# A change to a kernel

A Trainium2 kernel in Tile. Each change is traced through the code before it is run; then its result is given, and at the end why.

## The inputs

From the reference program:

~~~python
kernel_name = 'mk_recurrent_d1_jaxref_r4_dee1c3'
_drawn_inputs = setup_inputs
def setup_inputs(seed: int=0):
    np.random.seed(seed)
    _w = jnp.asarray
    def _L0_attn_setup():
        import jax, jax.numpy as jnp
        import numpy as np
        B, S, H = (4, 512, 512)
        key = jax.random.key(seed)
        k1, k2, k3 = jax.random.split(key, 3)
        xav_qkv = float(np.sqrt(6.0 / (H + 3 * H)))
        xav_out = float(np.sqrt(6.0 / (H + H)))
        return {'hidden_states': jax.random.normal(k1, (B, S, H), dtype=jnp.float32), 'w_qkv': jax.random.uniform(k2, (3 * H, H), minval=-xav_qkv, maxval=xav_qkv, dtype=jnp.float32), 'b_qkv': jnp.zeros((3 * H,), dtype=jnp.float32), 'w_out': jax.random.uniform(k3, (H, H), minval=-xav_out, maxval=xav_out, dtype=jnp.float32), 'b_out': jnp.zeros((H,), dtype=jnp.float32)}
    _L0_attn_in = _L0_attn_setup()
    def _L0_ffn_setup():
        import jax, jax.numpy as jnp
        import numpy as np
        TOP_K = 2
        EPS = 1e-06
        key = jax.random.key(seed)
        ks = jax.random.split(key, 5)
        B, S, D, E = (4, 512, 512, 8)
        sd = 1.0 / np.sqrt(D)
        return {'x': jax.random.normal(ks[0], (B, S, D), jnp.float32), 'router_w': jax.random.normal(ks[1], (D, E), jnp.float32) * sd, 'router_b': jnp.zeros((E,), jnp.float32), 'expert_w': jax.random.normal(ks[2], (E, D, D), jnp.float32) * sd, 'expert_b': jnp.zeros((E, D), jnp.float32), 'proj_w': jax.random.normal(ks[3], (D, D), jnp.float32) * sd, 'proj_b': jnp.zeros((D,), jnp.float32), 'norm_w': jnp.ones((D,), jnp.float32)}
    _L0_ffn_in = _L0_ffn_setup()
    _d = {'L0_attn_hidden_states': _L0_attn_in['hidden_states'], 'L0_attn_w_qkv': _L0_attn_in['w_qkv'], 'L0_attn_b_qkv': _L0_attn_in['b_qkv'], 'L0_attn_w_out': _L0_attn_in['w_out'], 'L0_attn_b_out': _L0_attn_in['b_out'], 'L0_ffn_router_w': _L0_ffn_in['router_w'], 'L0_ffn_router_b': _L0_ffn_in['router_b'], 'L0_ffn_expert_w': _L0_ffn_in['expert_w'], 'L0_ffn_expert_b': _L0_ffn_in['expert_b'], 'L0_ffn_proj_w': _L0_ffn_in['proj_w'], 'L0_ffn_proj_b': _L0_ffn_in['proj_b'], 'L0_ffn_norm_w': _L0_ffn_in['norm_w']}
    _x0 = _d['L0_attn_hidden_states']
    _d['L0_attn_hidden_states'] = jax.random.normal(jax.random.fold_in(jax.random.key(seed), 1), (2, 1024, 512), dtype=_x0.dtype)
    del _x0
    return _d
def setup_inputs(seed=0):
    import zlib
    import numpy as np
    out = dict(_drawn_inputs(seed))
    spreads = {'L0_attn_b_qkv': (0.0, 0.1),
     'L0_attn_b_out': (0.0, 0.1),
     'L0_ffn_router_b': (0.0, 0.446),
     'L0_ffn_expert_b': (0.0, 0.8),
     'L0_ffn_proj_b': (0.0, 0.387),
     'L0_ffn_norm_w': (1.0, 0.2)}
    factors = {}
    for name, (base, spread) in spreads.items():
        noise = np.random.default_rng([zlib.crc32(name.encode()), seed]).standard_normal(out[name].shape)
        drawn = base * np.exp(spread * noise) if base else spread * noise
        out[name] = jnp.asarray(drawn.astype(out[name].dtype))
    for name, factor in factors.items():
        out[name] = (out[name] * factor).astype(out[name].dtype)
    return out
~~~

## The kernel

This version passes the check below.

~~~python
import math
from contextlib import ExitStack
import concourse.bass as bass
import concourse.tile as tile
from concourse import mybir
from concourse.bass import ds, ts
from concourse.masks import make_identity
from concourse._compat import with_exitstack
FP = mybir.dt.float32
BF = mybir.dt.bfloat16
I32 = mybir.dt.int32
AF = mybir.ActivationFunctionType
ALU = mybir.AluOpType
AX = mybir.AxisListType
ENG = mybir.EngineType
PSUM = bass.MemoryType.PSUM
DRAM = bass.MemoryType.DRAM
P = 128
LN_EPS = 1e-5
RMS_EPS = 1e-6
LOWEST = -3.0e38
@with_exitstack
def kernel_body(
    ctx: ExitStack,
    tc: tile.TileContext,
    hidden: bass.AP,
    w_qkvT: bass.AP,
    b_qkv: bass.AP,
    w_outT: bass.AP,
    b_out: bass.AP,
    router_w: bass.AP,
    router_b: bass.AP,
    expert_w: bass.AP,
    expert_b: bass.AP,
    proj_w: bass.AP,
    proj_b: bass.AP,
    norm_w: bass.AP,
    out: bass.AP,
):
    nc = tc.nc
    B, S, H = hidden.shape
    E = router_w.shape[1]
    KC = H // P
    NTOK = B * S
    NT = NTOK // P
    ST = S // P
    G = 4
    SH = S // 512
    NS = 2 * NT + E - 1
    NSP = NS + 1
    scale = 1.0 / math.sqrt(H)
    x_d = hidden.rearrange("b (t p) h -> p (b t) h", p=P)
    out_d = out.rearrange("b (t p) h -> p (b t) h", p=P)
    const = ctx.enter_context(tc.tile_pool(name="const", bufs=1))
    keep = ctx.enter_context(tc.tile_pool(name="keep", bufs=1))
    dram = ctx.enter_context(tc.tile_pool(name="dram", bufs=1, space=DRAM))
    ps_big = ctx.enter_context(tc.tile_pool(name="ps_big", bufs=2, space=PSUM))
    ps_mm = ctx.enter_context(tc.tile_pool(name="ps_mm", bufs=4, space=PSUM))
    def pool(name, bufs=1, side="left"):
        guard = tc.tile_pool(name=name, bufs=bufs, side=side, reuse_waits="tile")
        return guard, guard.__enter__()
    def close(guard):
        guard.__exit__(None, None, None)
    free = set()
    def traced():
        return nc.cur_bb.bb.instructions
    def keep_order():
        last = {}
        for ins in traced():
            if ins.name in free:
                continue
            if ins.engine in last:
                tc.add_manual_dep(
                    ins,
                    last[ins.engine],
                    mybir.DependencyInfo(
                        mybir.DependencyClass.NoSync, mybir.DependencyReason.DATA
                    ),
                    reason="written order",
                )
            last[ins.engine] = ins.name
    pe, dve, act, gps, sp = nc.tensor, nc.vector, nc.scalar, nc.gpsimd, nc.sync
    QP = P // 4
    def spread(eng, z, rows):
        f = rows.shape[1] // 4
        for q in range(4):
            eng.dma_start(
                z[ts(q, QP)], rows[:, ts(q, f)].rearrange("(i a) f -> a i f", a=QP)
            )
    def turn(dst, z):
        dve.transpose(
            dst.rearrange("p j (i a) -> p i j a", a=QP), z.rearrange("p i (j b) -> p i j b", b=QP)
        )
    def in_turn(a):
        return a.rearrange("p (q j b) -> p j q b", q=4, b=QP)
    def own(a):
        return a.rearrange("p (j q b) -> p j q b", q=4, b=QP)
    xnT = [keep.tile([P, KC, S], FP, tag=f"xnT{b}", name=f"xnT{b}") for b in range(B)]
    vo = [keep.tile([P, ST, H], FP, tag=f"vo{b}", name=f"vo{b}") for b in range(B)]
    wqk = keep.tile([P, KC, H], FP, name="wqk")
    q0 = keep.tile([P, KC, S], FP, name="q0")
    wqkT = q0.rearrange("p c (n f) -> p (c n) f", f=H)
    xn_d = dram.tile([NTOK, H], FP, name="xn_d")
    ho_d = dram.tile([NS * P, H], FP, name="ho_d")
    raw_guard, raw = pool("raw", side="right")
    ln_guard, ln = pool("ln")
    E1 = E + 1
    HH = H // 2
    rwvo = ln.tile([P, KC, H + E1], FP, name="rwvo")
    rw = rwvo[:, :, HH : HH + E1]
    halves = ((0, HH), (HH + E1, HH))
    x = {}
    def load_x(t):
        x[t] = ln.tile([P, H], FP, tag="x", name=f"x{t}", bufs=8)
        sp.dma_start(x[t], x_d[:, t, :])
    wv_in = raw.tile([P, KC, H], FP, name="wv_in")
    wZ = [raw.tile([P, H // QP, P], FP, tag=f"wZ{i}", name=f"wZ{i}") for i in range(2)]
    wo = raw.tile([P, KC, H], FP, name="wo")
    bqkv = const.tile([P, 3, KC], FP, name="bqkv")
    bqk = const.tile([P, 2, KC], FP, name="bqk")
    for c in range(KC):
        sp.dma_start(wv_in[:, c, :], w_qkvT[ts(c, P), ts(2, H)])
    for n in range(2):
        act.dma_start(
            wo[:, :, ts(n, HH)], w_outT[:, ts(n, HH)].rearrange("(c p) h -> p c h", p=P)
        )
    act.dma_start(bqkv, b_qkv.rearrange("p (i c) -> p i c", i=3))
    act.dma_start(rw[:, :, 0:E], router_w.rearrange("(c p) e -> p c e", p=P))
    for t in range(2):
        load_x(t)
    spread(sp, wZ[0], w_qkvT[:, ts(0, H)])
    for t in range(2, 4):
        load_x(t)
    spread(sp, wZ[1], w_qkvT[:, ts(1, H)])
    for t in range(4, 8):
        load_x(t)
    ident = const.tile([P, P], FP, name="ident")
    make_identity(nc, ident)
    for q in range(4):
        for j in range(KC):
            gps.tensor_copy(bqk[ts(q, QP), :, j], bqkv[ts(j, QP), 0:2, q])
    ln_eps = const.tile([P, 1], FP, name="ln_eps")
    gps.memset(ln_eps, LN_EPS)
    rms_eps = const.tile([P, 1], FP, name="rms_eps")
    gps.memset(rms_eps, RMS_EPS)
    order = const.tile([P, E], FP, name="order")
    for e in range(E):
        gps.memset(order[:, e : e + 1], float(E - e))
    ones = const.tile([P, P], FP, name="ones")
    gps.memset(ones, 1.0)
    rb = const.tile([P, E1], FP, name="rb")
    act.dma_start(rb[:, 0:E], router_b.partition_broadcast(P))
    bo = const.tile([P, H], FP, name="bo")
    act.dma_start(bo, b_out.partition_broadcast(P))
    mv = const.tile([P, NT, 2], FP, name="mv")
    std = const.tile([P, NT], FP, name="std")
    rstd = const.tile([P, NT], FP, name="rstd")
    lg1 = const.tile([P, NT, E1], FP, name="lg1")
    lg = lg1[:, :, 0:E]
    ssq = const.tile([P, NT], FP, name="ssq")
    rms = const.tile([P, NT], FP, name="rms")
    rrms = const.tile([P, NT], FP, name="rrms")
    u = const.tile([P, KC], FP, name="u")
    csc = const.tile([P, NT], FP, name="csc")
    wgt = const.tile([P, 2, NT], FP, name="wgt")
    posi = const.tile([P, 2, NT], I32, name="posi")
    tok = const.tile([P, NSP], I32, name="tok")
    esl = const.tile([P, NSP], I32, name="esl")
    upper = const.tile([P, P], FP, name="upper")
    gps.memset(upper, 1.0)
    gps.affine_select(
        out=upper, in_=upper, pattern=[[1, P]], base=0, channel_multiplier=-1,
        compare_op=ALU.is_gt, fill=0.0,
    )
    iota = const.tile([P, P], FP, name="iota")
    gps.iota(
        iota, [[1, P]], base=0, channel_multiplier=0, allow_small_or_imprecise_dtypes=True
    )
    tpart = const.tile([P, 2, NT, 2], FP, name="tpart")
    gps.iota(
        tpart[:, :, :, 0], [[0, 2], [1, NT]], base=0, channel_multiplier=0,
        allow_small_or_imprecise_dtypes=True,
    )
    gps.iota(
        tpart[:, :, :, 1], [[0, 2], [0, NT]], base=0, channel_multiplier=1,
        allow_small_or_imprecise_dtypes=True,
    )
    carry = const.tile([P, E, NT], FP, name="carry")
    gps.memset(carry, 1.0)
    gps.memset(carry[:, :, 0:1], 0.0)
    def turn_w(dst, i):
        for r in range(KC):
            turn(dst[:, :, ts(r, P)], wZ[i][:, ts(r, 4), :])
    def weighted(w_, bias, name):
        s_ = raw.tile([P, H], FP, tag="s", name=name, bufs=3)
        for c in range(KC):
            b_ = bias[:, c : c + 1]
            if c:
                dve.scalar_tensor_tensor(s_, w_[:, c, :], b_, s_, ALU.mult, ALU.add)
            else:
                dve.tensor_scalar(s_, w_[:, c, :], b_, None, ALU.mult)
        return s_
    def columns(s_, name):
        ps = ps_mm.tile([P, 512], FP, tag="mm", name=name)
        for c in range(KC):
            pe.matmul(
                ps[:, c : c + 1], lhsT=s_[:, ts(c, P)], rhs=ones[:, 0:1], start=True, stop=True
            )
        return ps[:, 0:KC]
    def norm(g):
        gs = ts(g, 2)
        for t in (2 * g, 2 * g + 1):
            st = ln.tile([P, 6], FP, tag="bnst", name=f"bnst{t}", bufs=4)
            dve.bn_stats(st, x[t])
            dve.bn_aggr(mv[:, t, :], st)
        act.activation(
            std[:, gs], mv[:, gs, 1:2].rearrange("p t o -> p (t o)"), AF.Sqrt, bias=ln_eps
        )
        dve.reciprocal(rstd[:, gs], std[:, gs])
        for t in (2 * g, 2 * g + 1):
            xn = ln.tile([P, H], FP, tag="xn", name=f"xn{t}", bufs=3)
            dve.tensor_scalar(
                in_turn(xn), own(x[t]), mv[:, t, 0:1], rstd[:, t : t + 1],
                ALU.subtract, ALU.mult,
            )
            sp.dma_start(xn_d[ts(t, P), :], xn)
        for t in (2 * g, 2 * g + 1):
            xz[t] = ln.tile([P, 4, P], FP, tag="xz", name=f"xz{t}", bufs=4)
            spread(sp, xz[t], xn_d[ts(t, P), :])
        for t in (2 * g + 8, 2 * g + 9):
            if t < NT:
                load_x(t)
    xz = {}
    def turn_x(t):
        turn(xnT[t // ST][:, :, ts(t % ST, P)], xz.pop(t))
    wvT = raw.tile([P, KC, H], FP, name="wvT")
    for c in range(KC):
        ps = ps_mm.tile([P, 512], FP, tag="mm", name=f"wvt{c}").rearrange(
            "p (o f) -> p o f", o=KC
        )
        for oc in range(KC):
            pe.transpose(ps[:, oc, :], wv_in[:, c, ts(oc, P)], ident)
        if c % 2:
            act.copy(wvT[:, :, ts(c, P)], ps)
        else:
            dve.tensor_copy(wvT[:, :, ts(c, P)], ps)
    for n, (at_, size) in enumerate(halves):
        for hc in range(KC):
            ps = ps_mm.tile([P, 512], FP, tag="mm", name=f"pvo{hc}_{n}")
            for c in range(KC):
                pe.matmul(
                    ps[:, :size],
                    lhsT=wvT[:, c, ts(hc, P)],
                    rhs=wo[:, c, ts(n, HH)],
                    start=(c == 0),
                    stop=(c == KC - 1),
                )
            act.copy(rwvo[:, hc, at_ : at_ + size], ps[:, :size])
            if (n, hc) == (0, 0):
                norm(0)
                turn_w(wqkT[:, 0:KC], 0)
                sq_ = weighted(wqkT[:, 0:KC], bqk[:, 1], "sq")
            if (n, hc) == (1, 0):
                norm(1)
                turn_x(0)
                turn_x(1)
    dve.tensor_copy(rw[:, :, E], columns(sq_, "pw"))
    turn_w(wqkT[:, KC:], 1)
    sk_ = weighted(wqkT[:, KC:], bqk[:, 0], "sk")
    for t in range(NT):
        if t % 2 == 0 and t + 4 < NT:
            norm(t // 2 + 2)
        if t + 2 < NT:
            turn_x(t + 2)
        pv = ps_big.tile([P, 2, 512], FP, tag="big", name=f"pv{t}")
        for n, cols in enumerate((ds(0, HH + E1), ds(HH + E1, HH))):
            for c in range(KC):
                pe.matmul(
                    pv[:, n, : HH + E1 * (1 - n)],
                    lhsT=xnT[t // ST][:, c, ts(t % ST, P)],
                    rhs=rwvo[:, c, cols],
                    start=(c == 0),
                    stop=(c == KC - 1),
                )
        dst = vo[t // ST][:, t % ST, :].rearrange("p (n f) -> p n f", n=2)
        act.copy(dst, pv[:, :, 0:HH])
        if t == 0:
            bb = raw.tile([P, KC], FP, name="bb")
            dve.tensor_tensor(bb, bqkv[:, 0, :], bqkv[:, 1, :], ALU.mult)
            pbb = ps_mm.tile([P, 512], FP, tag="mm", name="pbb")
            pe.matmul(pbb[:, 0:KC], lhsT=ones, rhs=bb, start=True, stop=True)
            dve.tensor_reduce(rb[:, E:E1], pbb[:, 0:KC], AX.X, ALU.add)
        dve.tensor_tensor(lg1[:, t, :], pv[:, 0, HH : HH + E1], rb, ALU.add)
        if t == 3:
            dve.tensor_copy(u, columns(sk_, "pu"))
            vb = weighted(wo, bqkv[:, 2], "vb")
            pvb = ps_mm.tile([P, 512], FP, tag="mm", name="pvb")
        if t == 6:
            pe.matmul(pvb, lhsT=ones, rhs=vb, start=True, stop=True)
            dve.tensor_tensor(bo, pvb, bo, ALU.add)
            close(raw_guard)
            ew_guard, ewp = pool("ew", side="right")
            ew = ewp.tile([P, E, KC, H], FP, name="ew")
        if t == 12:
            for e in range(E):
                sp.dma_start(ew[:, e], expert_w[e].rearrange("(c p) f -> p c f", p=P))
    close(ln_guard)
    eb_guard, ebp = pool("eb", side="right")
    eb = ebp.tile([P, E, H], FP, name="eb")
    sp.dma_start(eb, expert_b.partition_broadcast(P))
    def queries(b, qT, oc):
        ps = ps_big.tile([P, SH, 512], FP, tag="big", name=f"pq{b}_{oc}")
        for half in range(SH):
            for c in range(KC):
                pe.matmul(
                    ps[:, half, :],
                    lhsT=wqk[:, c, ts(oc, P)],
                    rhs=xnT[b][:, c, ts(half, 512)],
                    start=(c == 0),
                    stop=(c == KC - 1),
                )
        act.activation(
            qT[:, oc, :], ps.rearrange("p a f -> p (a f)"), AF.Identity, bias=u[:, oc : oc + 1]
        )
    def product(hc):
        ps = ps_mm.tile([P, 512], FP, tag="mm", name=f"pqk{hc}")
        for c in range(KC):
            pe.matmul(
                ps,
                lhsT=wqkT[:, c, ts(hc, P)],
                rhs=wqkT[:, KC + c, :],
                start=(c == 0),
                stop=(c == KC - 1),
            )
        act.copy(wqk[:, hc, :], ps)
    rt_guard, rt = pool("rt")
    def bc(a):
        return a.unsqueeze(2).to_broadcast([P, NT, E])
    hot = rt.tile([P, 2, NT, E], FP, name="hot")
    def first_max(src, n):
        m = rt.tile([P, NT], FP, name=f"m{n}")
        dve.tensor_reduce(m, src, AX.X, ALU.max)
        key = rt.tile([P, NT, E], FP, name=f"key{n}")
        dve.tensor_tensor(key, src, bc(m), ALU.is_equal)
        dve.tensor_tensor(
            key, key, order.unsqueeze(1).to_broadcast([P, NT, E]), ALU.mult
        )
        km = rt.tile([P, NT], FP, name=f"km{n}")
        dve.tensor_reduce(km, key, AX.X, ALU.max)
        dve.tensor_tensor(hot[:, n], key, bc(km), ALU.is_equal)
        return m
    m1 = first_max(lg, 0)
    rest = rt.tile([P, NT, E], FP, name="rest")
    dve.scalar_tensor_tensor(rest, hot[:, 0], LOWEST, lg, ALU.mult, ALU.add)
    m2 = first_max(rest, 1)
    ex = rt.tile([P, NT], FP, name="ex")
    dve.tensor_tensor(ex, m2, m1, ALU.subtract)
    act.activation(ex, ex, AF.Exp)
    both = rt.tile([P, E, NT], FP, name="both")
    dve.tensor_tensor(both.rearrange("p e t -> p t e"), hot[:, 0], hot[:, 1], ALU.add)
    upto = rt.tile([P, E, NT], FP, name="upto")
    def flat(a):
        return a.rearrange("p a b -> p (a b)")
    dve.tensor_tensor_scan(flat(upto), flat(carry), flat(both), 0.0, ALU.mult, ALU.add)
    before = rt.tile([P, E, NT], FP, name="before")
    dve.tensor_tensor(before, upto, both, ALU.subtract)
    product(0)
    product(1)
    pk = ps_mm.tile([P, 512], FP, tag="mm", name="pk")
    pe.matmul(pk[:, 0:E], lhsT=ones, rhs=upto[:, :, NT - 1], start=True, stop=True)
    pr_ = ps_mm.tile([P, 512], FP, tag="mm", name="prank")
    pe.matmul(pr_[:, : E * NT], lhsT=upper, rhs=flat(both), start=True, stop=False)
    pe.matmul(pr_[:, : E * NT], lhsT=ones, rhs=flat(before), start=False, stop=True)
    cnt = rt.tile([P, E], I32, name="cnt")
    dve.tensor_scalar(cnt, pk[:, 0:E], float(P - 1), None, ALU.add)
    dve.tensor_scalar(cnt, cnt, 7, None, ALU.logical_shift_right)
    nsl = rt.tile([P, E], FP, name="nsl")
    dve.tensor_copy(nsl, cnt)
    end = rt.tile([P, E], FP, name="end")
    dve.tensor_tensor_scan(end, ones[:, 0:E], nsl, 0.0, ALU.mult, ALU.add)
    first = rt.tile([P, E], FP, name="first")
    dve.tensor_tensor(first, end, nsl, ALU.subtract)
    dve.tensor_scalar(first, first, float(P), None, ALU.mult)
    row = rt.tile([P, E, NT], FP, name="row")
    dve.tensor_tensor(
        row,
        pr_[:, : E * NT].rearrange("p (e t) -> p e t", e=E),
        first.unsqueeze(2).to_broadcast([P, E, NT]),
        ALU.add,
    )
    for n in range(2):
        dve.tensor_tensor(
            hot[:, n], hot[:, n], row.rearrange("p e t -> p t e"), ALU.mult
        )
    pos = rt.tile([P, 2, NT], FP, name="pos")
    dve.tensor_reduce(pos, hot, AX.X, ALU.add)
    dve.tensor_copy(posi, pos)
    loi = rt.tile([P, 2, NT], I32, name="loi")
    dve.tensor_scalar(loi, posi, P - 1, None, ALU.bitwise_and)
    lo = rt.tile([P, 2, NT], FP, name="lo")
    dve.tensor_copy(lo, loi)
    hi = rt.tile([P, 2, NT], FP, name="hi")
    dve.tensor_tensor(hi, pos, lo, ALU.subtract)
    dve.tensor_scalar(hi, hi, 1.0 / P, None, ALU.mult)
    tsel = rt.tile([P, 2 * NT, 2, NSP], BF, name="tsel")
    hsel = rt.tile([P, 2 * NT, NSP], BF, name="hsel")
    dve.tensor_tensor(
        hsel,
        iota[:, 0:NSP].unsqueeze(1).to_broadcast([P, 2 * NT, NSP]),
        flat(hi).unsqueeze(2).to_broadcast([P, 2 * NT, NSP]),
        ALU.is_equal,
    )
    tp = tpart.rearrange("p n t k -> p (n t) k")
    for k in range(2):
        dve.tensor_tensor(
            tsel[:, :, k, :],
            hsel,
            tp[:, :, k].unsqueeze(2).to_broadcast([P, 2 * NT, NSP]),
            ALU.mult,
        )
    product(2)
    product(3)
    queries(0, q0, 0)
    pt_ = ps_mm.tile([P, 512], FP, tag="mm", name="ptok")
    LG = 8
    for g in range(2 * NT // LG):
        lsel = rt.tile([P, LG, P], BF, tag="lsel", name=f"lsel{g}", bufs=4)
        dve.tensor_tensor(
            lsel,
            iota.unsqueeze(1).to_broadcast([P, LG, P]),
            flat(lo)[:, ts(g, LG)].unsqueeze(2).to_broadcast([P, LG, P]),
            ALU.is_equal,
        )
        for j in range(LG):
            i = g * LG + j
            pe.matmul(
                pt_[:, : 2 * NSP],
                lhsT=lsel[:, j, :],
                rhs=tsel[:, i].rearrange("p k s -> p (k s)"),
                start=(i == 0),
                stop=(i == 2 * NT - 1),
            )
    tk = rt.tile([P, 2, NSP], FP, name="tk")
    dve.tensor_copy(tk.rearrange("p k s -> p (k s)"), pt_[:, : 2 * NSP])
    dve.scalar_tensor_tensor(
        tok, tk[:, 0, :], float(P), tk[:, 1, :], ALU.mult, ALU.add
    )
    past = rt.tile([P, NSP, E], FP, name="past")
    dve.tensor_tensor(
        past,
        iota[:, 0:NSP].unsqueeze(2).to_broadcast([P, NSP, E]),
        end.unsqueeze(1).to_broadcast([P, NSP, E]),
        ALU.is_ge,
    )
    npast = rt.tile([P, NSP], FP, name="npast")
    dve.tensor_reduce(npast, past, AX.X, ALU.add)
    dve.tensor_scalar(esl, npast, float(E - 1), None, ALU.min)
    den2 = rt.tile([P, NT], FP, name="den2")
    dve.tensor_scalar(den2, ex, 1.0, None, ALU.add)
    dve.reciprocal(wgt[:, 0], den2)
    dve.tensor_tensor(wgt[:, 1], ex, wgt[:, 0], ALU.mult)
    dve.tensor_scalar(csc, lg1[:, :, E], scale, None, ALU.mult)
    close(rt_guard)
    for oc in range(1, KC):
        queries(0, q0, oc)
    mo_guard, mo = pool("mo", bufs=3)
    LR = 8
    regs, xg, xs_d, sz, gT = {}, {}, {}, {}, {}
    def expert_of(s):
        if s % LR == 0:
            n = min(LR, NS - s)
            was = len(traced())
            _, got = nc.values_load_multi_w_load_instructions(
                esl[0:1, s : s + n],
                engines=(ENG.PE, ENG.DVE),
                min_val=0,
                max_val=E - 1,
                skip_runtime_bounds_check_because="a count of comparisons, held below E",
            )
            regs.update({s + i: r for i, r in enumerate(got)})
            free.update(ins.name for ins in traced()[was:])
        return regs.pop(s)
    def gather(s):
        xg[s] = mo.tile([P, H], FP, tag="xg", name=f"xg{s}")
        gps.indirect_dma_start(
            out=xg[s],
            out_offset=None,
            in_=xn_d,
            in_offset=bass.IndirectOffsetOnAxis(ap=tok[:, s : s + 1], axis=0),
        )
    def put(s):
        xs_d[s] = dram.tile([P, H], FP, tag="xs_d", name=f"xs_d{s}", bufs=4)
        sp.dma_start(xs_d[s], xg.pop(s))
    def take(s):
        sz[s] = mo.tile([P, 4, P], FP, tag="sz", name=f"sz{s}")
        spread(sp, sz[s], xs_d.pop(s))
    def turn_s(s):
        gT[s] = mo.tile([P, KC, P], FP, tag="gT", name=f"gT{s}", bufs=2)
        turn(gT[s], sz.pop(s))
    def expert(s):
        r = expert_of(s)
        ph = ps_mm.tile([P, 512], FP, tag="mm", name=f"ph{s}")
        g_ = gT.pop(s)
        for c in range(KC):
            pe.matmul(
                ph,
                lhsT=g_[:, c, :],
                rhs=ew[:, ds(r, 1), c, :].rearrange("p e f -> p (e f)"),
                start=(c == 0),
                stop=(c == KC - 1),
            )
        h = mo.tile([P, H], FP, tag="h", name=f"h{s}")
        dve.tensor_tensor(
            h, ph, eb[:, ds(r, 1), :].rearrange("p e f -> p (e f)"), ALU.add
        )
        act.activation(h, h, AF.Silu)
        act.dma_start(ho_d[ts(s, P), :], h)
    steps = ((gather, 4), (put, 3), (take, 2), (turn_s, 1), (expert, 0))
    def pipeline(steps, i, n):
        for step, lead in steps:
            if 0 <= i + lead < n:
                step(i + lead)
    for s in range(-steps[0][1], NS):
        pipeline(steps, s, NS)
    close(mo_guard)
    close(eb_guard)
    close(ew_guard)
    q1_guard, q1p = pool("q1")
    q1 = q1p.tile([P, KC, S], FP, name="q1")
    qT = (q0, q1)
    at_guard, at = pool("at", bufs=2)
    cm_guard, cm = pool("cm", bufs=2)
    pw = cm.tile([P, KC, H], FP, name="pw", bufs=1)
    pb = cm.tile([P, H], FP, name="pb", bufs=1)
    nw = cm.tile([P, H], FP, name="nw", bufs=1)
    hg, cs_d, cz, ct, xr, y = {}, {}, {}, {}, {}, {}
    pr_d, pz, pT, rden, base = {}, {}, {}, {}, {}
    def fetch(t):
        hg[t] = []
        for n in range(2):
            g_ = cm.tile([P, H], FP, tag=f"hg{n}", name=f"hg{n}_{t}")
            gps.indirect_dma_start(
                out=g_,
                out_offset=None,
                in_=ho_d,
                in_offset=bass.IndirectOffsetOnAxis(ap=posi[:, n, t : t + 1], axis=0),
            )
            hg[t].append(g_)
    def combine(t):
        a_, b_ = hg.pop(t)
        act.activation(a_, a_, AF.Copy, scale=wgt[:, 0, t : t + 1])
        cb = cm.tile([P, H], FP, tag="cb", name=f"cb{t}")
        dve.scalar_tensor_tensor(cb, b_, wgt[:, 1, t : t + 1], a_, ALU.mult, ALU.add)
        cs_d[t] = dram.tile([P, H], FP, tag="cs_d", name=f"cs_d{t}", bufs=4)
        sp.dma_start(cs_d[t], cb)
    def take_c(t):
        xr[t] = cm.tile([P, H], FP, tag="xr", name=f"xr{t}")
        sp.dma_start(xr[t], xn_d[ts(t, P), :])
        cz[t] = cm.tile([P, 4, P], FP, tag="cz", name=f"cz{t}")
        spread(sp, cz[t], cs_d.pop(t))
    def turn_c(t):
        ct[t] = cm.tile([P, KC, P], FP, tag="ct", name=f"ct{t}")
        turn(ct[t], cz.pop(t))
        gps.tensor_tensor(in_turn(xr[t]), in_turn(xr[t]), own(pb), ALU.add)
    def project(t):
        po = ps_mm.tile([P, 512], FP, tag="mm", name=f"po{t}")
        c_ = ct.pop(t)
        for c in range(KC):
            pe.matmul(
                po, lhsT=c_[:, c, :], rhs=pw[:, c, :], start=(c == 0), stop=(c == KC - 1)
            )
        y[t] = cm.tile([P, H], FP, tag="y", name=f"y{t}", bufs=5)
        dve.tensor_tensor(own(y[t]), own(po), in_turn(xr.pop(t)), ALU.add)
        sq = cm.tile([P, H], FP, tag="sq", name=f"sq{t}", bufs=1)
        act.activation(sq, y[t], AF.Square, accum_out=ssq[:, t : t + 1])
    def gates(ts_):
        g_ = ds(ts_[0], len(ts_))
        act.activation(rms[:, g_], ssq[:, g_], AF.Sqrt, bias=rms_eps, scale=1.0 / H)
        dve.reciprocal(rrms[:, g_], rms[:, g_])
        for t in ts_:
            base[t] = cm.tile([P, H], FP, tag="base", name=f"base{t}", bufs=3)
            sp.dma_start(base[t], x_d[:, t, :])
            dve.scalar_tensor_tensor(y[t], y[t], rrms[:, t : t + 1], nw, ALU.mult, ALU.mult)
            act.activation(y[t], y[t], AF.Silu)
            bg = cm.tile([P, H], FP, tag="bg", name=f"bg{t}", bufs=1)
            gps.tensor_tensor(bg, bo, y[t], ALU.mult)
            gps.tensor_tensor(base[t], base[t], bg, ALU.add)
    def scores(t):
        b, qt = divmod(t, ST)
        sc = ps_big.tile([P, SH, 512], FP, tag="big", name=f"sc{t}")
        for half in range(SH):
            for c in range(KC):
                pe.matmul(
                    sc[:, half, :],
                    lhsT=qT[b][:, c, ts(qt, P)],
                    rhs=xnT[b][:, c, ts(half, 512)],
                    start=(c == 0),
                    stop=(c == KC - 1),
                )
        fl = sc.rearrange("p a f -> p (a f)")
        nm = at.tile([P, 1], FP, tag="nm", name=f"nm{t}")
        dve.tensor_reduce(nm, fl, AX.X, ALU.max)
        ct_ = csc[:, t : t + 1]
        dve.tensor_scalar(nm, nm, -scale, ct_, ALU.mult, ALU.subtract)
        dve.tensor_tensor(nm, nm, ct_, ALU.add)
        pr = at.tile([P, S], FP, tag="pr", name=f"pr{t}")
        den = at.tile([P, 1], FP, tag="den", name=f"den{t}")
        act.activation(in_turn(pr), own(fl), AF.Exp, bias=nm, scale=scale, accum_out=den)
        pr_d[t] = dram.tile([P, S], FP, tag="pr_d", name=f"pr_d{t}", bufs=3)
        sp.dma_start(pr_d[t], pr)
        rden[t] = at.tile([P, 1], FP, tag="rden", name=f"rden{t}", bufs=3)
        dve.reciprocal(rden[t], den)
    def take_p(t):
        pz[t] = at.tile([P, 4, 2 * P], FP, tag="pz", name=f"pz{t}")
        spread(sp, pz[t], pr_d.pop(t))
    def turn_p(t):
        pT[t] = at.tile([P, ST, P], FP, tag="pT", name=f"pT{t}")
        turn(pT[t], pz.pop(t))
    def attend(t, parts):
        b, qt = divmod(t, ST)
        p_, g_, x_, r_ = pT.pop(t), y.pop(t), base.pop(t), rden.pop(t)
        o = at.tile([P, H], FP, tag="o", name=f"o{t}")
        w_ = H // parts
        for n in range(parts):
            po = ps_mm.tile([P, 512], FP, tag="mm", name=f"so{t}_{n}")
            for kt in range(ST):
                pe.matmul(
                    po[:, :w_],
                    lhsT=p_[:, kt, :],
                    rhs=vo[b][:, kt, ts(n, w_)],
                    start=(kt == 0),
                    stop=(kt == ST - 1),
                )
            o_ = o[:, ts(n, w_)]
            dve.scalar_tensor_tensor(
                o_, po[:, :w_], r_, g_[:, ts(n, w_)], ALU.mult, ALU.mult
            )
            dve.tensor_tensor(o_, o_, x_[:, ts(n, w_)], ALU.add)
            sp.dma_start(out_d[:, t, ts(n, w_)], o_)
    def both_of(step, k):
        for t in (2 * k, 2 * k + 1):
            if t < NT:
                step(t)
    sp.dma_start(pb, proj_b.partition_broadcast(P))
    sp.dma_start(nw, norm_w.partition_broadcast(P))
    for q in range(4):
        sp.dma_start(pw[ts(q, QP)], proj_w[ts(q, P), :].rearrange("(j b) f -> b j f", b=QP))
    both_of(fetch, 0)
    scores(0)
    both_of(combine, 0)
    take_p(0)
    both_of(take_c, 0)
    both_of(fetch, 1)
    for t in range(NT):
        k, odd = divmod(t, 2)
        turn_p(t)
        if odd:
            both_of(turn_c, k + 1)
        elif t:
            gates((t, t + 1))
        if t + 1 < NT:
            scores(t + 1)
            take_p(t + 1)
        if t < KC:
            queries(1, q1, t)
        if t == 0:
            both_of(turn_c, 0)
            both_of(project, 0)
            gates((0, 1))
        if odd:
            both_of(project, k + 1)
            both_of(fetch, k + 2)
        else:
            both_of(combine, k + 1)
            both_of(take_c, k + 1)
        attend(t, 2 if t == NT - 1 else 1)
    for guard in (cm_guard, at_guard, q1_guard):
        close(guard)
    keep_order()
_INS = [
    "L0_attn_hidden_states",
    "L0_attn_w_qkv",
    "L0_attn_b_qkv",
    "L0_attn_w_out",
    "L0_attn_b_out",
    "L0_ffn_router_w",
    "L0_ffn_router_b",
    "L0_ffn_expert_w",
    "L0_ffn_expert_b",
    "L0_ffn_proj_w",
    "L0_ffn_proj_b",
    "L0_ffn_norm_w",
]
def kernel(**inputs):
    import numpy as _np
    import concourse.bacc as _bacc
    import concourse.tile as _tile
    from concourse import mybir as _mybir
    from concourse.bass_utils import run_bass_kernel_spmd as _run
    laid = {n: _np.asarray(inputs[n]) for n in _INS}
    laid["L0_attn_w_qkv"] = laid["L0_attn_w_qkv"].T
    laid["L0_attn_w_out"] = laid["L0_attn_w_out"].T
    laid["L0_attn_b_qkv"] = laid["L0_attn_b_qkv"].reshape(-1, 128).T
    nc = _bacc.Bacc("TRN2", target_bir_lowering=False, num_devices=1)
    arrays, args = {}, []
    for name in _INS:
        a = _np.ascontiguousarray(laid[name])
        arrays[f"in_{name}_dram"] = a
        args.append(
            nc.dram_tensor(
                f"in_{name}_dram", a.shape, _mybir.dt.from_np(a.dtype), kind="ExternalInput"
            ).ap()
        )
    shape = inputs["L0_attn_hidden_states"].shape
    args.append(
        nc.dram_tensor(
            "out_0_dram", shape, _mybir.dt.from_np(_np.dtype("float32")), kind="ExternalOutput"
        ).ap()
    )
    with _tile.TileContext(nc) as tc:
        kernel_body(tc, *args)
    r = _run(nc, [arrays], core_ids=[0])
    return r.results[0]["out_0_dram"]
~~~

## The check

Each version is built for the chip and then run in the instruction-level simulator with its race detector on. The run must end, and the outputs must be finite and agree with the reference within bounds. A version can fail by a data race, a semaphore race, a deadlock, NaN or inf, wrong values, a read of memory that it has not written, or a refusal by the build. The simulator fills memory that was never written with NaN and refuses most reads of bytes that still belong to an earlier tile. Tile gives a tile its slot at its first write; tiles of one tag take their slots in the order in which the code first writes them, while other ready work may be reordered; a deadlock over slots is found when the kernel is built. The race detector takes semaphore waits and drains, with what follows from them, as order. Queue order serves between TensorE's matmuls and transposes, except in the row-tile case below; on another engine it does not order a compute instruction's write after an earlier compute instruction's read, whatever the distance. It also counts as data races, when nothing orders them, two engines on one PSUM bank and 32-partition quadrant, reads included; two matmuls from different row tiles of one tiling mode into one bank and quadrant; and two Pool instructions in which different Q7 cores both read or both write the same 16 partitions, the cores being counted from each operand's start partition. A wait on an engine's compute instruction covers its earlier compute instructions. Most reads of SBUF or PSUM bytes last written under another tensor's name are refused, padding included.

## Change 1, to the kernel above

~~~diff
--- before.py
+++ after.py
@@ -81,16 +81,25 @@
             last[ins.engine] = ins.name
     pe, dve, act, gps, sp = nc.tensor, nc.vector, nc.scalar, nc.gpsimd, nc.sync
     QP = P // 4
+    def put(d, rows):
+        sp.dma_start(d.rearrange("q p f -> p q f"), rows.rearrange("p (q f) -> p q f", q=4))
+    def take(z, d):
+        sp.dma_start(z.rearrange("p i f -> p (i f)"), d.rearrange("q (a i) f -> (q a) (i f)", i=4))
+    def turn(dst, z):
+        dve.transpose(
+            dst.rearrange("p j (a i) -> p i j a", a=QP), z.rearrange("p i (j b) -> p i j b", b=QP)
+        )
     def spread(eng, z, rows):
-        f = rows.shape[1] // 4
         for q in range(4):
             eng.dma_start(
-                z[ts(q, QP)], rows[:, ts(q, f)].rearrange("(i a) f -> a i f", a=QP)
-            )
-    def turn(dst, z):
-        dve.transpose(
-            dst.rearrange("p j (i a) -> p i j a", a=QP), z.rearrange("p i (j b) -> p i j b", b=QP)
-        )
+                z[ts(q, QP)], rows[:, ts(q, P)].rearrange("(i a) f -> a i f", a=QP)
+            )
+    def turn_w(dst, z):
+        for r in range(KC):
+            dve.transpose(
+                dst[:, :, ts(r, P)].rearrange("p j (i a) -> p i j a", a=QP),
+                z[:, ts(r, 4), :].rearrange("p i (j b) -> p i j b", b=QP),
+            )
     def in_turn(a):
         return a.rearrange("p (q j b) -> p j q b", q=4, b=QP)
     def own(a):
@@ -118,20 +127,21 @@
     wo = raw.tile([P, KC, H], FP, name="wo")
     bqkv = const.tile([P, 3, KC], FP, name="bqkv")
     bqk = const.tile([P, 2, KC], FP, name="bqk")
+    def load_wo(n):
+        act.dma_start(
+            wo[:, :, ts(n, HH)], w_outT[:, ts(n, HH)].rearrange("(c p) h -> p c h", p=P)
+        )
+    load_wo(0)
+    act.dma_start(bqkv, b_qkv.rearrange("p (i c) -> p i c", i=3))
+    act.dma_start(rw[:, :, 0:E], router_w.rearrange("(c p) e -> p c e", p=P))
     for c in range(KC):
         sp.dma_start(wv_in[:, c, :], w_qkvT[ts(c, P), ts(2, H)])
-    for n in range(2):
-        act.dma_start(
-            wo[:, :, ts(n, HH)], w_outT[:, ts(n, HH)].rearrange("(c p) h -> p c h", p=P)
-        )
-    act.dma_start(bqkv, b_qkv.rearrange("p (i c) -> p i c", i=3))
-    act.dma_start(rw[:, :, 0:E], router_w.rearrange("(c p) e -> p c e", p=P))
     for t in range(2):
         load_x(t)
-    spread(sp, wZ[0], w_qkvT[:, ts(0, H)])
+    load_wo(1)
     for t in range(2, 4):
         load_x(t)
-    spread(sp, wZ[1], w_qkvT[:, ts(1, H)])
+    spread(sp, wZ[0], w_qkvT[:, ts(0, H)])
     for t in range(4, 8):
         load_x(t)
     ident = const.tile([P, P], FP, name="ident")
@@ -149,9 +159,9 @@
     ones = const.tile([P, P], FP, name="ones")
     gps.memset(ones, 1.0)
     rb = const.tile([P, E1], FP, name="rb")
-    act.dma_start(rb[:, 0:E], router_b.partition_broadcast(P))
+    gps.dma_start(rb[:, 0:E], router_b.partition_broadcast(P))
     bo = const.tile([P, H], FP, name="bo")
-    act.dma_start(bo, b_out.partition_broadcast(P))
+    gps.dma_start(bo, b_out.partition_broadcast(P))
     mv = const.tile([P, NT, 2], FP, name="mv")
     std = const.tile([P, NT], FP, name="std")
     rstd = const.tile([P, NT], FP, name="rstd")
@@ -188,9 +198,6 @@
     carry = const.tile([P, E, NT], FP, name="carry")
     gps.memset(carry, 1.0)
     gps.memset(carry[:, :, 0:1], 0.0)
-    def turn_w(dst, i):
-        for r in range(KC):
-            turn(dst[:, :, ts(r, P)], wZ[i][:, ts(r, 4), :])
     def weighted(w_, bias, name):
         s_ = raw.tile([P, H], FP, tag="s", name=name, bufs=3)
         for c in range(KC):
@@ -218,21 +225,41 @@
         )
         dve.reciprocal(rstd[:, gs], std[:, gs])
         for t in (2 * g, 2 * g + 1):
-            xn = ln.tile([P, H], FP, tag="xn", name=f"xn{t}", bufs=3)
+            xn = ln.tile([P, H], FP, tag="xn", name=f"xn{t}", bufs=6)
             dve.tensor_scalar(
                 in_turn(xn), own(x[t]), mv[:, t, 0:1], rstd[:, t : t + 1],
                 ALU.subtract, ALU.mult,
             )
-            sp.dma_start(xn_d[ts(t, P), :], xn)
+            xn_[t] = xn
+            if t < DIRECT:
+                xw[t] = ln.tile([P, H], FP, tag="xw", name=f"xw{t}", bufs=2)
+                dve.tensor_scalar(
+                    xw[t], x[t], mv[:, t, 0:1], rstd[:, t : t + 1], ALU.subtract, ALU.mult
+                )
         for t in (2 * g, 2 * g + 1):
-            xz[t] = ln.tile([P, 4, P], FP, tag="xz", name=f"xz{t}", bufs=4)
-            spread(sp, xz[t], xn_d[ts(t, P), :])
+            if t >= DIRECT:
+                xs = dram.tile([4, P, P], FP, tag="xn_s", name=f"xn_s{t}", bufs=4)
+                put(xs, xn_[t])
+                xz[t] = ln.tile([P, 4, P], FP, tag="xz", name=f"xz{t}", bufs=4)
+                take(xz[t], xs)
+        for t in (2 * g, 2 * g + 1):
+            sp.dma_start(xn_d[ts(t, P), :], xn_[t])
         for t in (2 * g + 8, 2 * g + 9):
             if t < NT:
                 load_x(t)
-    xz = {}
+    xz, xn_, xw = {}, {}, {}
+    DIRECT = 4
     def turn_x(t):
-        turn(xnT[t // ST][:, :, ts(t % ST, P)], xz.pop(t))
+        dst = xnT[t // ST][:, :, ts(t % ST, P)]
+        if t >= DIRECT:
+            turn(dst, xz.pop(t))
+            return
+        ps = ps_mm.tile([P, 512], FP, tag="mm", name=f"xt{t}").rearrange(
+            "p (j f) -> p j f", j=KC
+        )
+        for j in range(KC):
+            pe.transpose(ps[:, j, :], xw[t][:, ts(j, P)], ident)
+        dve.tensor_copy(dst, ps)
     wvT = raw.tile([P, KC, H], FP, name="wvT")
     for c in range(KC):
         ps = ps_mm.tile([P, 512], FP, tag="mm", name=f"wvt{c}").rearrange(
@@ -240,10 +267,7 @@
         )
         for oc in range(KC):
             pe.transpose(ps[:, oc, :], wv_in[:, c, ts(oc, P)], ident)
-        if c % 2:
-            act.copy(wvT[:, :, ts(c, P)], ps)
-        else:
-            dve.tensor_copy(wvT[:, :, ts(c, P)], ps)
+        dve.tensor_copy(wvT[:, :, ts(c, P)], ps)
     for n, (at_, size) in enumerate(halves):
         for hc in range(KC):
             ps = ps_mm.tile([P, 512], FP, tag="mm", name=f"pvo{hc}_{n}")
@@ -258,15 +282,18 @@
             act.copy(rwvo[:, hc, at_ : at_ + size], ps[:, :size])
             if (n, hc) == (0, 0):
                 norm(0)
-                turn_w(wqkT[:, 0:KC], 0)
+            if (n, hc) == (0, 2):
+                norm(1)
+                turn_w(wqkT[:, 0:KC], wZ[0])
                 sq_ = weighted(wqkT[:, 0:KC], bqk[:, 1], "sq")
-            if (n, hc) == (1, 0):
-                norm(1)
-                turn_x(0)
-                turn_x(1)
+                bb = raw.tile([P, KC], FP, name="bb")
+                dve.tensor_tensor(bb, bqkv[:, 0, :], bqkv[:, 1, :], ALU.mult)
+    pbb = ps_mm.tile([P, 512], FP, tag="mm", name="pbb")
+    pe.matmul(pbb[:, 0:KC], lhsT=ones, rhs=bb, start=True, stop=True)
+    dve.tensor_reduce(rb[:, E:E1], pbb[:, 0:KC], AX.X, ALU.add)
+    turn_x(0)
+    turn_x(1)
     dve.tensor_copy(rw[:, :, E], columns(sq_, "pw"))
-    turn_w(wqkT[:, KC:], 1)
-    sk_ = weighted(wqkT[:, KC:], bqk[:, 0], "sk")
     for t in range(NT):
         if t % 2 == 0 and t + 4 < NT:
             norm(t // 2 + 2)
@@ -284,18 +311,17 @@
                 )
         dst = vo[t // ST][:, t % ST, :].rearrange("p (n f) -> p n f", n=2)
         act.copy(dst, pv[:, :, 0:HH])
-        if t == 0:
-            bb = raw.tile([P, KC], FP, name="bb")
-            dve.tensor_tensor(bb, bqkv[:, 0, :], bqkv[:, 1, :], ALU.mult)
-            pbb = ps_mm.tile([P, 512], FP, tag="mm", name="pbb")
-            pe.matmul(pbb[:, 0:KC], lhsT=ones, rhs=bb, start=True, stop=True)
-            dve.tensor_reduce(rb[:, E:E1], pbb[:, 0:KC], AX.X, ALU.add)
         dve.tensor_tensor(lg1[:, t, :], pv[:, 0, HH : HH + E1], rb, ALU.add)
-        if t == 3:
+        if t == 2:
+            spread(sp, wZ[1], w_qkvT[:, ts(1, H)])
+        if t == 5:
+            turn_w(wqkT[:, KC:], wZ[1])
+            sk_ = weighted(wqkT[:, KC:], bqk[:, 0], "sk")
+        if t == 7:
             dve.tensor_copy(u, columns(sk_, "pu"))
             vb = weighted(wo, bqkv[:, 2], "vb")
             pvb = ps_mm.tile([P, 512], FP, tag="mm", name="pvb")
-        if t == 6:
+        if t == 9:
             pe.matmul(pvb, lhsT=ones, rhs=vb, start=True, stop=True)
             dve.tensor_tensor(bo, pvb, bo, ALU.add)
             close(raw_guard)
@@ -463,9 +489,11 @@
     close(rt_guard)
     for oc in range(1, KC):
         queries(0, q0, oc)
+    pw_guard, pwp = pool("pw")
+    pw = pwp.tile([P, KC, H], FP, name="pw")
     mo_guard, mo = pool("mo", bufs=3)
     LR = 8
-    regs, xg, xs_d, sz, gT = {}, {}, {}, {}, {}
+    regs, xg, xs, sz, gT = {}, {}, {}, {}, {}
     def expert_of(s):
         if s % LR == 0:
             n = min(LR, NS - s)
@@ -488,12 +516,12 @@
             in_=xn_d,
             in_offset=bass.IndirectOffsetOnAxis(ap=tok[:, s : s + 1], axis=0),
         )
-    def put(s):
-        xs_d[s] = dram.tile([P, H], FP, tag="xs_d", name=f"xs_d{s}", bufs=4)
-        sp.dma_start(xs_d[s], xg.pop(s))
-    def take(s):
+    def put_s(s):
+        xs[s] = dram.tile([4, P, P], FP, tag="xs", name=f"xs{s}", bufs=4)
+        put(xs[s], xg.pop(s))
+    def take_s(s):
         sz[s] = mo.tile([P, 4, P], FP, tag="sz", name=f"sz{s}")
-        spread(sp, sz[s], xs_d.pop(s))
+        take(sz[s], xs.pop(s))
     def turn_s(s):
         gT[s] = mo.tile([P, KC, P], FP, tag="gT", name=f"gT{s}", bufs=2)
         turn(gT[s], sz.pop(s))
@@ -515,13 +543,18 @@
         )
         act.activation(h, h, AF.Silu)
         act.dma_start(ho_d[ts(s, P), :], h)
-    steps = ((gather, 4), (put, 3), (take, 2), (turn_s, 1), (expert, 0))
+    steps = ((gather, 4), (put_s, 3), (take_s, 2), (turn_s, 1), (expert, 0))
     def pipeline(steps, i, n):
         for step, lead in steps:
             if 0 <= i + lead < n:
                 step(i + lead)
     for s in range(-steps[0][1], NS):
         pipeline(steps, s, NS)
+        if s == LR:
+            for q in range(4):
+                sp.dma_start(
+                    pw[ts(q, QP)], proj_w[ts(q, P), :].rearrange("(j b) f -> b j f", b=QP)
+                )
     close(mo_guard)
     close(eb_guard)
     close(ew_guard)
@@ -530,11 +563,10 @@
     qT = (q0, q1)
     at_guard, at = pool("at", bufs=2)
     cm_guard, cm = pool("cm", bufs=2)
-    pw = cm.tile([P, KC, H], FP, name="pw", bufs=1)
     pb = cm.tile([P, H], FP, name="pb", bufs=1)
     nw = cm.tile([P, H], FP, name="nw", bufs=1)
-    hg, cs_d, cz, ct, xr, y = {}, {}, {}, {}, {}, {}
-    pr_d, pz, pT, rden, base = {}, {}, {}, {}, {}
+    hg, cs, cz, ct, xr, y = {}, {}, {}, {}, {}, {}
+    ps_, pz, pT, rden, base = {}, {}, {}, {}, {}
     def fetch(t):
         hg[t] = []
         for n in range(2):
@@ -551,13 +583,13 @@
         act.activation(a_, a_, AF.Copy, scale=wgt[:, 0, t : t + 1])
         cb = cm.tile([P, H], FP, tag="cb", name=f"cb{t}")
         dve.scalar_tensor_tensor(cb, b_, wgt[:, 1, t : t + 1], a_, ALU.mult, ALU.add)
-        cs_d[t] = dram.tile([P, H], FP, tag="cs_d", name=f"cs_d{t}", bufs=4)
-        sp.dma_start(cs_d[t], cb)
+        cs[t] = dram.tile([4, P, P], FP, tag="cs", name=f"cs{t}", bufs=4)
+        put(cs[t], cb)
     def take_c(t):
         xr[t] = cm.tile([P, H], FP, tag="xr", name=f"xr{t}")
         sp.dma_start(xr[t], xn_d[ts(t, P), :])
         cz[t] = cm.tile([P, 4, P], FP, tag="cz", name=f"cz{t}")
-        spread(sp, cz[t], cs_d.pop(t))
+        take(cz[t], cs.pop(t))
     def turn_c(t):
         ct[t] = cm.tile([P, KC, P], FP, tag="ct", name=f"ct{t}")
         turn(ct[t], cz.pop(t))
@@ -606,13 +638,13 @@
         pr = at.tile([P, S], FP, tag="pr", name=f"pr{t}")
         den = at.tile([P, 1], FP, tag="den", name=f"den{t}")
         act.activation(in_turn(pr), own(fl), AF.Exp, bias=nm, scale=scale, accum_out=den)
-        pr_d[t] = dram.tile([P, S], FP, tag="pr_d", name=f"pr_d{t}", bufs=3)
-        sp.dma_start(pr_d[t], pr)
+        ps_[t] = dram.tile([4, P, 2 * P], FP, tag="ps", name=f"ps{t}", bufs=3)
+        put(ps_[t], pr)
         rden[t] = at.tile([P, 1], FP, tag="rden", name=f"rden{t}", bufs=3)
         dve.reciprocal(rden[t], den)
     def take_p(t):
         pz[t] = at.tile([P, 4, 2 * P], FP, tag="pz", name=f"pz{t}")
-        spread(sp, pz[t], pr_d.pop(t))
+        take(pz[t], ps_.pop(t))
     def turn_p(t):
         pT[t] = at.tile([P, ST, P], FP, tag="pT", name=f"pT{t}")
         turn(pT[t], pz.pop(t))
@@ -641,14 +673,12 @@
         for t in (2 * k, 2 * k + 1):
             if t < NT:
                 step(t)
+    both_of(fetch, 0)
+    scores(0)
+    take_p(0)
     sp.dma_start(pb, proj_b.partition_broadcast(P))
     sp.dma_start(nw, norm_w.partition_broadcast(P))
-    for q in range(4):
-        sp.dma_start(pw[ts(q, QP)], proj_w[ts(q, P), :].rearrange("(j b) f -> b j f", b=QP))
-    both_of(fetch, 0)
-    scores(0)
     both_of(combine, 0)
-    take_p(0)
     both_of(take_c, 0)
     both_of(fetch, 1)
     for t in range(NT):
@@ -657,7 +687,9 @@
         if odd:
             both_of(turn_c, k + 1)
         elif t:
+            both_of(combine, k + 1)
             gates((t, t + 1))
+            both_of(take_c, k + 1)
         if t + 1 < NT:
             scores(t + 1)
             take_p(t + 1)
@@ -666,15 +698,14 @@
         if t == 0:
             both_of(turn_c, 0)
             both_of(project, 0)
+            both_of(combine, 1)
             gates((0, 1))
+            both_of(take_c, 1)
         if odd:
             both_of(project, k + 1)
             both_of(fetch, k + 2)
-        else:
-            both_of(combine, k + 1)
-            both_of(take_c, k + 1)
         attend(t, 2 if t == NT - 1 else 1)
-    for guard in (cm_guard, at_guard, q1_guard):
+    for guard in (cm_guard, at_guard, q1_guard, pw_guard):
         close(guard)
     keep_order()
 _INS = [
~~~

### Trace

1. Diff in order.
 - New `put(d, rows)`, `take(z, d)`; `turn` writes `(a i)` instead of `(i a)`; `spread` fixed to width P; `turn_w(dst, z)` keeps the old order inside.
 - Load order: `load_wo(0)`, `bqkv`, `rw` first on ACT; `load_wo(1)` later; `wZ[0]` after x3; `rb`, `bo` loaded from `gps`.
 - `norm`: `xn` bufs 6; tag `xw` (bufs=2) for t<4; DRAM tag `xn_s` (4) for t≥4; `xn_d` store moved later.
 - `turn_x`: PE transposes through `ps_mm` tag `mm` for t<4. `wvT` copies all on DVE.
 - `norm(1)` moved to (0, 2), together with `turn_w`, `sq_`, `bb`; `pbb`, `turn_x(0)`, `turn_x(1)` after the loop.
 - `wZ[1]` loaded at t=2, turned at 5, `sk_` used at 7, `pvb` at 9.
 - Pool `pw` opened before `mo`, filled at s==8; xs/cs/ps DRAM tiles take shape [4,P,...]; combine/take_c moved; closing list extended.

2. Layout of put/take/turn. `put` gives d[q,p,f] = rows[p, q*128+f]. `take` gives z[q*32+a, i, f] = d[q, 4a+i, f]; the merge (q a) holds because the q step is 16384 = 32*512. `turn` gives dst[q*32+b, j, 4a+i] = z[q*32+a, i, j*32+b] = rows[4a+i, q*128+j*32+b]. With rows in `in_turn` order this is feature j*128+q*32+b of token 4a+i, so column = token and partition = q*32+b. Correct for token 0 (a=0,i=0), token 5 (a=1,i=1) and token 127 (a=31,i=3).

3. Do the other users agree? `pr` is 1024 wide: f=256, j=8, d [4,P,256], z [P,4,256]; same algebra. `cb` is in natural order: partition q*32+b, chunk j holds feature q*128+j*32+b, and `pw` is loaded as `proj_w[ts(q, P), :].rearrange("(j b) f -> b j f")`, the same feature. `wZ` has 16 row groups; `turn_w` keeps `(i a)` to match `spread`. The layouts agree.

4. Names. Old `put(s)`/`take(s)` became `put_s`/`take_s`, so the generic ones are not overwritten. `xs` inside `norm` is local. `xn_`, `xw`, `DIRECT` are bound before the first `norm(0)` call. `pw` is a string in `columns(sq_, "pw")` and a variable only later. No clash found.

5. Space. The tightest point is t=9 to the close of `ln`. keep: 32768+32768+8192+16384 = 90112. ln: rwvo 8352, x 16384, xn 12288, xz 8192, xw 4096, bnst 128 = 49440. const about 6816. ew 65536. Total 211904 against about 208 KiB: about 1 KiB spare. The expert phase: 90112+6816+65536+16384+8192+22528 = 209568. Both fit.

6. New slots of tag `xw`, two of them. `norm(0)` at (0, 0) runs `dve.tensor_scalar(xw[t], x[t], ...)` for t=0 and 1: both slots taken. The only reader is `pe.transpose(ps[:, j, :], xw[t][:, ts(j, P)], ident)` in `turn_x`, called for 0 and 1 only after the `halves` loop. `norm(1)` at (0, 2) writes `xw[2]` and `xw[3]`. Question: can DVE get past the write of `xw[2]`, which needs a slot that is released only by the transposes of `xt0`?

7. What does PE need to reach `xt0`? Written PE order: `wvt` transposes, `pvo` for n=0 and 1, then `pe.matmul(pbb[:, 0:KC], lhsT=ones, rhs=bb, ...)`, then the transposes of `turn_x(0)`. `keep_order()` adds an edge from each instruction to the previous one on its engine; only the register loads in `free` are exempt. So the `xt0` transposes come after the `pbb` matmul. `pbb` and `xt0` also share tag `mm`, whose first writes come in written order.

8. What does the `pbb` matmul need? Its `rhs=bb` is written by `dve.tensor_tensor(bb, bqkv[:, 0, :], bqkv[:, 1, :], ALU.mult)`, placed at (0, 2) after `norm(1)`, `turn_w` and `weighted`. In DVE written order `bb` stands after the write of `xw[2]`. The chain is:
 - xw2 write (DVE) waits for the release of xw0, thus for the xt0 transposes (PE);
 - xt0 transposes wait behind the pbb matmul (PE order);
 - pbb matmul waits for bb (DVE);
 - bb waits behind the xw2 write (DVE order).
 A closed cycle.

9. Can anything open the cycle? The second slot, xw1, is read only by `turn_x(1)`, later still. `bufs=2` on the tile call fixes the count, and `t < DIRECT` with DIRECT=4 makes t=2 write `xw`. No other call reads xw0 earlier: the old `turn_x(0)` at (1, 0) was removed. DVE cannot advance `bb`, for it is not in `free`. The `pvo` matmuls themselves are no obstacle: the ACT Sqrt of `norm(1)` needs only bn_aggr results ahead of xw2, so ACT goes on copying `rwvo`, and PE stops exactly at `pbb`. The cycle stands without timing.

10. Is `xn` at bufs=6 a second block? `norm(1)` takes slots 3 and 4, `norm(2)` 5 and 6; the stores on SP release them. x tiles: 8 slots, and `load_x(8)` in `norm(0)` waits for readers of x0 that stand before it. No cycle there.

11. Remaining places. `rb`/`bo` from `gps`: plain DMAs, legal there. `wZ[1]` is loaded at t=2 and read at 5, before `close(raw_guard)` at 9; `sk_` at 5 precedes `columns(sk_)` at 7. `u` is written at 7, ahead of `queries`. `pw` is filled at s==8, well before `project`; the pools close in the order cm, at, q1, pw, last opened first. The PE transposes write fp32 into one bank of 512 columns, and DVE reads them after. `combine(2)` and `combine(3)` at t=0 read what `both_of(fetch, 1)` gathered before the loop; at t=2, `combine(4)` and `combine(5)` read the fetch of k+2=2 at t=1. The DVE transpose now has an output step of 4 elements in its innermost dim; the Trainium skill does not say that this is refused for a 4-byte dtype.

12. Weighing: layouts, names and space close, with space the narrowest at about 1 KiB. The cycle of step 8 lies near the start and holds on every schedule that keeps the written order, so slot allocation at build time should find it before anything runs. The forecast is a deadlock over the `xw` slots.

Verdict before the run: it deadlocks (chance of passing: 4 in 100).

### Result

The version deadlocked.

~~~text
DeadlockException: Deadlock detected!
Tile xw2_257 (needed by I-258, InstTensorScalarPtr from kernel.py::236) is waiting for a slot of tag 'xw' of pool 'ln' (bufs=2); all of that tag's slots are held by xw0_223, xw1_227.
If the tiles on a line above must be live at the same time, raise bufs= for their tag or give some of them another tag.
  line 751, in kernel: with _tile.TileContext(nc) as tc:
~~~

## Trying a fix

Steps 6 to 9 found it: `xw2_257` at I-258 is the `norm(1)` write, `xw0_223` and `xw1_227` the two slots of `bufs=2`. Both transposes must precede that write while `xw` has two slots in `ln`; four there would total 216000 bytes against about 208 KiB, by step 5.

~~~diff
--- before.py
+++ after.py
@@ -284,4 +284,6 @@
                 norm(0)
             if (n, hc) == (0, 2):
+                turn_x(0)
+                turn_x(1)
                 norm(1)
                 turn_w(wqkT[:, 0:KC], wZ[0])
@@ -292,6 +294,4 @@
     pe.matmul(pbb[:, 0:KC], lhsT=ones, rhs=bb, start=True, stop=True)
     dve.tensor_reduce(rb[:, E:E1], pbb[:, 0:KC], AX.X, ALU.add)
-    turn_x(0)
-    turn_x(1)
     dve.tensor_copy(rw[:, :, E], columns(sq_, "pw"))
     for t in range(NT):
~~~

With `turn_x(0)` and `turn_x(1)` ahead of `norm(1)`, the transposes need only `ident`, the two written tiles and `mm` slots that earlier ACT copies release, so `xw2` and `xw3` find free slots. `turn_x(2)` and `turn_x(3)` follow later, and no fifth `xw` tile exists. Byte totals stay unchanged. The remaining risk is a later fault that the deadlock hid, chiefly the new transpose output step. Chance of passing: 85 in 100.

The patched version passed the check.

The pass bears out the `xw` cycle, and the check finds no second fault behind it; the patched version was not run on a chip. The patch cures it, but gives up the late placing of `turn_x(0)` and `turn_x(1)`: `pvo3_0` and later matmuls now follow them. "Both transposes must precede that write" is too strict: `xw2` needs only those of `turn_x(0)`. "earlier ACT copies" misses DVE, which releases the `wvt` tiles.

## Why change 1 failed

A tile takes its slot at its first write and keeps it until all its accesses, reads and writes, are done. That rule is Tile's; the message shows its effect but not the `bb` leg, which comes from the code and `keep_order()`. Before the change there was no tag `xw`: `norm` wrote `xn` and `xz`, and `turn_x` read `xz` on DVE, so no slot in this path waited for a PE transpose behind `pbb`.

On a chip. The build stops while the instructions are being ordered, so no program exists and nothing reaches a chip.

The trace in hindsight. The forecast was right, with the real cause. Steps 6 to 9 decided it: two slots, the late reader, and the leg through `pbb` and `bb`. Recounted, `ln` is 49440 bytes, the total at t=9 is 211904 against about 208 KiB, and the expert phase is 209568; all agree with the trace.

The doubt in step 11, the DVE transpose whose output steps 4 elements in its innermost dim, is settled for the build and simulator: the patched version keeps that line. The layouts of steps 2 and 3 are likewise kept there and pass. The patch changes no pool and no slot count, so the space total of step 5 and the `xn` tag at 6 slots, cleared in step 10, passed as they stand.

To carry over. When a tag is added or its `bufs` cut, or a tile's reader is moved later or its writer earlier, look at each first write of that tag and count the tile together with the earlier ones whose last reader still stands after it. If the count exceeds `bufs`, trace what that last reader waits for, through data, slots and any pinned order, on every engine. If the chain comes back to the waiting write for all of that tag's slots, it is a deadlock.
